# A change to a kernel

A Trainium2 kernel in Tile for eight cores. Each change is traced through the code before it is run; then its result is given, and at the end why.

## The inputs

From the reference program:

~~~python
kernel_name = 'mk_flamingo_gated_d1_seqx_r4_1cbab5'
~~~

The reference program's inputs, by name, type and shape, before any split over the cores:

~~~text
x: bfloat16 [2, 1024, 256]
ctx_1024: bfloat16 [2, 64, 256]
g_xattn: bfloat16 [1]
g_ffn: bfloat16 [1]
L0_xattn_Wq: bfloat16 [256, 1024]
L0_xattn_Wk: bfloat16 [256, 1024]
L0_xattn_Wv: bfloat16 [256, 1024]
L0_xattn_Wo: bfloat16 [1024, 256]
L0_xattn_bo: bfloat16 [256]
L0_ffn_gate_w: bfloat16 [256, 8]
L0_ffn_w1: bfloat16 [8, 256, 1024]
L0_ffn_b1: bfloat16 [8, 1024]
L0_ffn_w2: bfloat16 [8, 1024, 256]
L0_ffn_b2: bfloat16 [8, 256]
~~~

## The kernel

This version passes the check below.

~~~python
from contextlib import ExitStack
from concourse import mybir
import concourse.bass as bass
from concourse.libnrt import CoreAddress, get_dma_mask_from_physical, logical_to_physical_core_id
from concourse.masks import make_identity
BF = mybir.dt.bfloat16
F32 = mybir.dt.float32
U32 = mybir.dt.uint32
AF = mybir.ActivationFunctionType
ALU = mybir.AluOpType
AX = mybir.AxisListType
WF = 768
def input_shard_spec():
    return {"x": ("core_a", ("core_b", "hbm"), None), "ctx_1024": ("core_a", None, None)}
def nth_engine(mask, n):
    return [1 << i for i in range(16) if mask >> i & 1][n]
def kernel(tc, ins, outs):
    nc = tc.nc
    V, S, P, T = nc.vector, nc.scalar, nc.gpsimd, nc.tensor
    with (
        tc.sbuf_pool(name="sb", bufs=1) as sb,
        tc.psum_pool(name="ps", bufs=8) as ps,
        nc.allow_low_precision(reason="bf16 probabilities and residual"),
        tc.manual_schedule(),
        ExitStack() as stack,
    ):
        n_ps = [0]
        def bank(dt=F32):
            n_ps[0] += 1
            return ps.tile([128, 512 if dt == F32 else 1024], dt, tag="bank", name=f"bank{n_ps[0]}")
        def tile(shape, dt, name):
            return sb.tile(shape, dt, name=name)
        xt = tile([128, 2, 256], BF, "xt")
        ctx = tile([64, 256], BF, "ctx")
        wq = tile([128, 2, 1024], BF, "wq")
        wk = tile([128, 2, 1024], BF, "wk")
        wv = tile([128, 2, 1024], BF, "wv")
        wo = tile([128, 8, 256], BF, "wo")
        qsrc = ins["L0_xattn_Wq"].rearrange("(c p) f -> p c f", p=128)
        nc.sync.dma_start(out=xt[:], in_=ins["x"].rearrange("o (t p) d -> p (o t) d", p=128))
        S.dma_start(out=ctx[:], in_=ins["ctx_1024"].rearrange("o k d -> (o k) d"))
        nc.sync.dma_start(out=wk[:], in_=ins["L0_xattn_Wk"].rearrange("(c p) f -> p c f", p=128))
        nc.sync.dma_start(out=wq[:, :, 0:512], in_=qsrc[:, :, 0:512])
        nc.sync.dma_start(out=wq[:, :, 512:1024], in_=qsrc[:, :, 512:1024])
        gx = tile([128, 2], BF, "gx")
        nc.sync.dma_start(out=gx[:, 0:1], in_=ins["g_xattn"][:].unsqueeze(0).broadcast_to([128, 1]))
        nc.sync.dma_start(out=wv[:], in_=ins["L0_xattn_Wv"].rearrange("(c p) f -> p c f", p=128))
        nc.sync.dma_start(out=wo[:], in_=ins["L0_xattn_Wo"].rearrange("(c p) f -> p c f", p=128))
        nc.sync.dma_start(out=gx[:, 1:2], in_=ins["g_ffn"][:].unsqueeze(0).broadcast_to([128, 1]))
        bo = tile([128, 256], BF, "bo")
        nc.sync.dma_start(out=bo[:], in_=ins["L0_xattn_bo"][:].unsqueeze(0).broadcast_to([128, 256]))
        gate = tile([128, 2, 8], BF, "gate")
        nc.sync.dma_start(out=gate[:], in_=ins["L0_ffn_gate_w"].rearrange("(c p) e -> p c e", p=128))
        b1r = tile([64, 128], BF, "b1r")
        nc.sync.dma_start(out=b1r[:], in_=ins["L0_ffn_b1"].rearrange("e (j p) -> (e j) p", p=128))
        w1p = tile([128, 8, 2, WF], BF, "w1p")
        for e in range(8):
            nc.sync.dma_start(
                out=w1p[:, e], in_=ins["L0_ffn_w1"][e].rearrange("(c p) f -> p c f", p=128)[:, :, 0:WF]
            )
        b2b = tile([128, 8, 256], BF, "b2b")
        nc.sync.dma_start(out=b2b[:], in_=ins["L0_ffn_b2"][:].unsqueeze(0).broadcast_to([128, 8, 256]))
        warm = tile([128, 512], BF, "warm")
        V.memset(warm[:], 0.0)
        ones = tile([1, 128], BF, "ones")
        V.memset(ones[:], 1.0)
        onesf = tile([1, 128], F32, "onesf")
        V.memset(onesf[:], 1.0)
        eps = tile([128, 1], F32, "eps")
        V.memset(eps[:], 1e-5)
        ind2 = tile([128, 2], BF, "ind2")
        V.memset(ind2[:], 0.0)
        V.memset(ind2[0:64, 0:1], 1.0)
        V.memset(ind2[64:128, 1:2], 1.0)
        onesq = tile([128, 128], BF, "onesq")
        V.memset(onesq[:], 1.0 / 256.0)
        mone = tile([128, 2], F32, "mone")
        V.memset(mone[:], -1.0)
        ident = tile([128, 128], BF, "ident")
        make_identity(nc, ident[:])
        ktb = tile([128, 8, 128], BF, "ktb")
        P.memset(ktb[:], 0.0)
        vtb = tile([128, 8, 128], BF, "vtb")
        P.memset(vtb[:], 0.0)
        pieces = [(0, slice(0, 256)), (1, slice(0, 128)), (1, slice(128, 256))]
        yall = [tile([128, 7, 256], BF, f"yall{t}") for t in range(2)]
        for piece in yall:
            P.memset(piece[:], 0.0)
        lall = tile([1, 4, 8], F32, "lall")
        cc = stack.enter_context(
            tc.collective(
                replica_groups=[list(range(8))], shared_outs=[lall[:, 0:3, :], *(piece[:] for piece in yall)], sems=1 + len(pieces)
            )
        )
        recv = cc.sems
        S.preload_act_table_set("natural_log_exp_and_others")
        def dummies(n):
            w = bank()
            for _ in range(n):
                T.matmul(w[:], lhsT=warm[:, 0:128], rhs=warm[:], start=True, stop=True)
        dummies(5)
        st1 = tile([128, 2, 6], F32, "st1")
        mv1 = tile([128, 2, 2], F32, "mv1")
        ln1 = tile([128, 2], F32, "ln1")
        rs1 = tile([128, 2], F32, "rs1")
        xn = tile([128, 2, 256], BF, "xn")
        xnT = tile([128, 2, 256], BF, "xnT")
        for t in range(2):
            V.bn_stats(out=st1[:, t, :], in_=xt[:, t, :])
            V.bn_aggr(out=mv1[:, t, :], in_=st1[:, t, :])
            S.activation(out=ln1[:, t : t + 1], in_=mv1[:, t, 1:2], func=AF.Ln, bias=eps[:])
            S.activation(out=rs1[:, t : t + 1], in_=ln1[:, t : t + 1], func=AF.Exp, scale=-0.5)
        ctxT = tile([128, 2, 64], BF, "ctxT")
        tp = bank(BF)
        for c in range(2):
            T.transpose(tp[:, c * 64 : (c + 1) * 64], ctx[:, c * 128 : (c + 1) * 128], ident[0:64, 0:64])
        S.copy(ctxT[:].rearrange("p c k -> p (c k)"), tp[:, 0:128])
        dummies(2)
        for t in range(2):
            V.tensor_scalar(
                xn[:, t, :], xt[:, t, :], mv1[:, t, 0:1], rs1[:, t : t + 1], op0=ALU.subtract, op1=ALU.mult
            )
        for t in range(2):
            tp = bank(BF)
            for c in range(2):
                T.transpose(tp[:, c * 128 : (c + 1) * 128], xn[:, t, c * 128 : (c + 1) * 128], ident[:])
            V.tensor_copy(xnT[:, :, t * 128 : (t + 1) * 128], tp[:, 0:256].rearrange("p (c k) -> p c k", c=2))
        def ctx_proj(w):
            b = bank()
            for j in range(8):
                for c in range(2):
                    T.matmul(
                        b[:, j * 64 : (j + 1) * 64],
                        lhsT=w[:, c, j * 128 : (j + 1) * 128],
                        rhs=ctxT[:, c, :],
                        start=(c == 0),
                        stop=(c == 1),
                    )
            return b[:].rearrange("p (j k) -> p j k", j=8)
        kb = ctx_proj(wk)
        k_top = S.mul(ktb[0:64, :, 0:64], kb[0:64], 0.125)
        k_bot = V.tensor_scalar(ktb[64:128, :, 64:128], kb[64:128], 0.125, None, op0=ALU.mult)
        tc.declare_no_dep(k_bot.ins, k_top.ins, reason="disjoint partitions")
        qT = tile([128, 8, 256], BF, "qT")
        for g in range(4):
            b = bank()
            for jj in range(2):
                j = 2 * g + jj
                for c in range(2):
                    T.matmul(
                        b[:, jj * 256 : (jj + 1) * 256],
                        lhsT=wq[:, c, j * 128 : (j + 1) * 128],
                        rhs=xnT[:, c, :],
                        start=(c == 0),
                        stop=(c == 1),
                    )
            dst = qT[:, 2 * g : 2 * g + 2, :].rearrange("p j k -> p (j k)")
            if g == 1:
                V.tensor_copy(dst, b[:])
            else:
                S.copy(dst, b[:])
        def tok(t):
            return slice(t * 128, (t + 1) * 128)
        nmx = tile([128, 2, 16], BF, "nmx")
        rcx = tile([128, 2, 16], BF, "rcx")
        et = tile([128, 2, 8, 128], BF, "et")
        pT = tile([128, 2, 8, 128], BF, "pT")
        vwo = tile([128, 8, 256], BF, "vwo")
        sT = {}
        def per_key(src, t, h):
            return src[:, t, h : h + 1].broadcast_to([128, 64])
        def js(hf):
            return slice(hf * 4, hf * 4 + 4)
        def row_max(t, hf):
            b = bank()
            for jj in range(4):
                j = hf * 4 + jj
                T.matmul(b[:, jj * 128 : (jj + 1) * 128], lhsT=qT[:, j, tok(t)], rhs=ktb[:, j, :], start=True, stop=True)
            V.tensor_reduce(
                out=nmx[:, t, hf * 8 : hf * 8 + 8],
                in_=b[:].rearrange("p (h k) -> p h k", h=8),
                axis=AX.X,
                op=ALU.max,
                negate=True,
            )
        def scores_T(t, hf):
            b = sT[t, hf] = bank()
            for jj in range(4):
                T.matmul(
                    b[:, jj * 128 : (jj + 1) * 128],
                    lhsT=ktb[:, hf * 4 + jj, :],
                    rhs=qT[:, hf * 4 + jj, tok(t)],
                    start=(jj == 0),
                    stop=False,
                    skip_group_check=True,
                )
        def exps(t, hf):
            b = sT[t, hf]
            for jj in range(4):
                for hh in range(2):
                    T.matmul(
                        b[hh * 64 : hh * 64 + 64, jj * 128 : (jj + 1) * 128],
                        lhsT=per_key(nmx, t, 8 * hf + 2 * jj + hh),
                        rhs=ident[:],
                        start=False,
                        stop=True,
                        skip_group_check=True,
                    )
            S.activation(out=et[:, t, js(hf)].rearrange("p j k -> p (j k)"), in_=b[:], func=AF.Exp)
        def sums(t, hf):
            b = bank()
            for jj in range(4):
                T.matmul(b[:, 2 * jj : 2 * jj + 2], lhsT=et[:, t, hf * 4 + jj, :], rhs=ind2[:], start=True, stop=True)
            V.reciprocal(rcx[:, t, hf * 8 : hf * 8 + 8], b[:, 0:8])
        def probs(t, hf):
            b = bank(BF)
            for jj in range(4):
                for hh in range(2):
                    T.transpose(
                        b[hh * 64 : hh * 64 + 64, jj * 128 : (jj + 1) * 128],
                        per_key(rcx, t, 8 * hf + 2 * jj + hh),
                        ident[:],
                    )
            V.tensor_tensor(
                pT[:, t, js(hf)].rearrange("p j k -> p (j k)"),
                et[:, t, js(hf)].rearrange("p j k -> p (j k)"),
                b[:, 0:512],
                op=ALU.mult,
            )
        def vwo_group(q, copy):
            b = bank()
            for jj in range(2):
                j = 2 * q + jj
                T.matmul(b[:, jj * 256 : (jj + 1) * 256], lhsT=vtb[:, j, :], rhs=wo[:, j, :], start=True, stop=True)
            copy(vwo[:, 2 * q : 2 * q + 2, :].rearrange("p j k -> p (j k)"), b[:])
        g2 = tile([128, 2], F32, "g2")
        tg = tile([128, 2], F32, "tg")
        xb = tile([128, 2, 256], BF, "xb")
        tgbo = tile([128, 256], BF, "tgbo")
        def tanh_gate(i):
            c = slice(i, i + 1)
            P.tensor_scalar(g2[:, c], gx[:, c], 2.0, 80.0, op0=ALU.mult, op1=ALU.min)
            S.activation(out=g2[:, c], in_=g2[:, c], func=AF.Exp)
            P.tensor_scalar(g2[:, c], g2[:, c], 1.0, None, op0=ALU.add)
            P.tensor_tensor(tg[:, c], g2[:, c], mone[:, c], op=ALU.pow)
            P.tensor_scalar(tg[:, c], tg[:, c], -2.0, 1.0, op0=ALU.mult, op1=ALU.add)
        row_max(0, 0)
        scores_T(0, 0)
        row_max(1, 0)
        scores_T(1, 0)
        row_max(0, 1)
        tanh_gate(0)
        row_max(1, 1)
        exps(0, 0)
        vb = ctx_proj(wv)
        v_top = S.copy(vtb[0:64, :, 0:64], vb[0:64])
        v_bot = V.tensor_copy(vtb[64:128, :, 64:128], vb[64:128])
        tc.declare_no_dep(v_bot.ins, v_top.ins, reason="disjoint partitions")
        P.tensor_scalar(tgbo[:], bo[:], tg[:, 0:1], None, op0=ALU.mult)
        for t in range(2):
            P.tensor_tensor(xb[:, t, :], tgbo[:], xt[:, t, :], op=ALU.add)
        exps(1, 0)
        scores_T(0, 1)
        exps(0, 1)
        sums(0, 0)
        scores_T(1, 1)
        exps(1, 1)
        sums(1, 0)
        sums(0, 1)
        probs(0, 0)
        vwo_group(0, V.tensor_copy)
        vwo_group(1, S.copy)
        probs(1, 0)
        obank = [bank(), bank()]
        def attn_out(t, hf):
            for j in range(hf * 4, hf * 4 + 4):
                T.matmul(obank[t][:, 0:256], lhsT=pT[:, t, j, :], rhs=vwo[:, j, :], start=(j == 0), stop=(j == 7))
        sums(1, 1)
        probs(0, 1)
        vwo_group(2, S.copy)
        probs(1, 1)
        vwo_group(3, S.copy)
        tanh_gate(1)
        attn_out(0, 0)
        attn_out(0, 1)
        gb = bank()
        for c in range(2):
            T.matmul(gb[:, 0:8], lhsT=onesq[:], rhs=gate[:, c, :], start=(c == 0), stop=(c == 1))
        gatec = tile([128, 2, 8], BF, "gatec")
        V.tensor_tensor(gatec[:], gate[:], gb[:, 0:8].unsqueeze(1).broadcast_to([128, 2, 8]), op=ALU.subtract)
        attn_out(1, 0)
        attn_out(1, 1)
        x2 = tile([128, 2, 256], BF, "x2")
        st2 = tile([128, 2, 6], F32, "st2")
        mv2 = tile([128, 2, 2], F32, "mv2")
        ln2 = tile([128, 2], F32, "ln2")
        rs2 = tile([128, 2], F32, "rs2")
        def fillers(a, b):
            w = bank()
            for e in range(a, b):
                T.matmul(w[:], lhsT=w1p[:, e, 0, 0:128], rhs=warm[:], start=True, stop=True)
        x2n = tile([128, 2, 256], BF, "x2n")
        x2nT = tile([128, 2, 256], BF, "x2nT")
        x2T = tile([128, 2, 256], BF, "x2T")
        z = tile([128, 2, 8], F32, "z")
        def transposed(src, t, dst, copy):
            tp = bank(BF)
            for c in range(2):
                T.transpose(tp[:, c * 128 : (c + 1) * 128], src[:, t, c * 128 : (c + 1) * 128], ident[:])
            copy(dst[:, :, tok(t)], tp[:, 0:256].rearrange("p (c k) -> p c k", c=2))
        def ln2_apply(t):
            V.tensor_scalar(
                x2n[:, t, :], x2[:, t, :], mv2[:, t, 0:1], rs2[:, t : t + 1], op0=ALU.subtract, op1=ALU.mult
            )
        zb = [None, None]
        def residual(t):
            V.scalar_tensor_tensor(x2[:, t, :], obank[t][:, 0:256], tg[:, 0:1], xb[:, t, :], op0=ALU.mult, op1=ALU.add)
        def stats(t):
            V.bn_stats(out=st2[:, t, :], in_=x2[:, t, :])
        def rstd(t):
            V.bn_aggr(out=mv2[:, t, :], in_=st2[:, t, :])
            S.activation(out=ln2[:, t : t + 1], in_=mv2[:, t, 1:2], func=AF.Ln, bias=eps[:])
            S.activation(out=rs2[:, t : t + 1], in_=ln2[:, t : t + 1], func=AF.Exp, scale=-0.5)
        def logits(t):
            zb[t] = bank()
            for c in range(2):
                T.matmul(zb[t][:, 0:8], lhsT=x2T[:, c, tok(t)], rhs=gatec[:, c, :], start=(c == 0), stop=(c == 1))
        def z_out(t):
            V.tensor_scalar(z[:, t, :], zb[t][:, 0:8], 1.0 / 1024.0, None, op0=ALU.mult)
        residual(0)
        stats(0)
        transposed(x2, 0, x2T, S.copy)
        residual(1)
        rstd(0)
        stats(1)
        logits(0)
        transposed(x2, 1, x2T, S.copy)
        fillers(0, 2)
        rstd(1)
        logits(1)
        fillers(2, 3)
        z_out(0)
        z_out(1)
        S.preload_act_table(AF.Gelu)
        lg = bank()
        for t in range(2):
            T.matmul(lg[0:1, 0:8], lhsT=rs2[:, t : t + 1], rhs=z[:, t, :], start=(t == 0), stop=(t == 1))
        ln2_apply(0)
        V.tensor_copy(lall[:, 3, :], lg[0:1, 0:8])
        tp1 = bank(BF)
        T.transpose(tp1[:, 0:64], b1r[:], ident[0:64, 0:64])
        b1T = tile([128, 64], F32, "b1T")
        S.copy(b1T[:], tp1[:, 0:64])
        for arm in tc.SwitchCoreId([mybir.EngineType.Pool], n=128):
            rank = arm.logical % 8
            sends = []
            for slot in range(3):
                peer = rank // 4 * 4 + (rank - 1 - slot) % 4
                phys = logical_to_physical_core_id(arm.logical - rank + peer, arm.node_id_4)
                mask = get_dma_mask_from_physical(arm.pa.phys, phys)
                sends.append(
                    bass.RemoteDMATransfer(
                        dma_engine_mask=nth_engine(mask, slot),
                        srcs=[lall[:, 3, :]],
                        dsts=[
                            bass.Dst(
                                lall[:, slot, :],
                                rid=arm.pa.rid,
                                pnc=CoreAddress.from_physical(phys).pnc,
                                write_sem=recv[0].sem,
                            )
                        ],
                        alu_op=bass.HOSTGEN_ALU_COPY,
                    )
                )
            cc.remote_dma_fused(sends)
        cc.wait_inc(recv[0], 3, acquire=[lall[:, 0:3, :]])
        ln2_apply(1)
        transposed(x2n, 0, x2nT, S.copy)
        transposed(x2n, 1, x2nT, S.copy)
        fillers(3, 8)
        logit = tile([1, 8], F32, "logit")
        V.tensor_reduce(out=logit[:], in_=lall[:].rearrange("p r e -> p e r"), axis=AX.X, op=ALU.add)
        top = tile([1, 8], F32, "top")
        V.max(top[:], logit[:])
        idx = tile([1, 8], U32, "idx")
        V.max_index(idx[:], top[:], logit[:])
        def load_idx(eng, k):
            return nc.values_load(
                idx[0:1, k : k + 1],
                engines=(eng.engine,),
                min_val=0,
                max_val=7,
                skip_runtime_bounds_check_because="max_index over 8 values returns 0..7",
            )
        w1r = tile([128, 2, 2, 1024 - WF], BF, "w1r")
        w2s = tile([128, 2, 8, 256], BF, "w2s")
        es = []
        def load_w2(k):
            nc.sync.dma_start(
                out=w2s[:, k], in_=ins["L0_ffn_w2"][bass.ds(es[k], 1)].rearrange("o (c p) f -> p (o c) f", p=128)
            )
        def load_w1(k):
            nc.sync.dma_start(
                out=w1r[:, k],
                in_=ins["L0_ffn_w1"][bass.ds(es[k], 1)].rearrange("o (c p) f -> p (o c) f", p=128)[:, :, WF:1024],
            )
        es.append(load_idx(nc.sync, 0))
        load_w2(0)
        load_w1(0)
        es.append(load_idx(nc.sync, 1))
        load_w1(1)
        load_w2(1)
        b1s = tile([128, 2, 8], F32, "b1s")
        ev = []
        for k in range(2):
            ev.append(load_idx(V, k))
            V.tensor_copy(b1s[:, k, :], b1T[:, bass.ds(ev[k] * 8, 8)])
        d = tile([1, 1], F32, "d")
        V.tensor_sub(d[:], top[:, 0:1], top[:, 1:2])
        th = tile([1, 1], F32, "th")
        S.activation(out=th[:], in_=d[:], func=AF.Tanh, scale=0.5)
        cw1 = tile([1, 2], F32, "cw1")
        V.tensor_scalar(cw1[:, 0:1], th[:], 0.5, 0.5, op0=ALU.mult, op1=ALU.add)
        V.tensor_scalar(cw1[:, 1:2], th[:], -0.5, 0.5, op0=ALU.mult, op1=ALU.add)
        hT = tile([128, 2, 8, 256], BF, "hT")
        ep = []
        cw = tile([128, 2], F32, "cw")
        x2b = tile([128, 2, 256], F32, "x2b")
        def ffn1(k, g):
            b = bank()
            for jj in range(2):
                j = 2 * g + jj
                for c in range(2):
                    if j * 128 < WF:
                        w = w1p[:, bass.ds(ep[k], 1), c, j * 128 : (j + 1) * 128].rearrange("p o f -> p (o f)")
                    else:
                        w = w1r[:, k, c, j * 128 - WF : (j + 1) * 128 - WF]
                    T.matmul(b[:, jj * 256 : (jj + 1) * 256], lhsT=w, rhs=x2nT[:, c, :], start=(c == 0), stop=(c == 1))
            if g != 1:
                for jj in range(2):
                    j = 2 * g + jj
                    S.activation(
                        out=hT[:, k, j, :], in_=b[:, jj * 256 : (jj + 1) * 256], func=AF.Gelu, bias=b1s[:, k, j : j + 1]
                    )
            else:
                pre = tile([128, 2, 256], F32, f"pre{k}{g}")
                V.tensor_tensor(
                    pre[:],
                    b[:].rearrange("p (j k) -> p j k", j=2),
                    b1s[:, k, 2 * g : 2 * g + 2].unsqueeze(2).broadcast_to([128, 2, 256]),
                    op=ALU.add,
                )
                S.activation(out=hT[:, k, 2 * g : 2 * g + 2, :], in_=pre[:], func=AF.Gelu)
        for k in range(2):
            ep.append(load_idx(T, k))
            for g in range(3):
                ffn1(k, g)
        cb = bank()
        T.matmul(cb[:, 0:2], lhsT=onesf[:], rhs=cw1[:], start=True, stop=True)
        V.tensor_scalar(cw[:], cb[:, 0:2], tg[:, 1:2], None, op0=ALU.mult)
        def add_b2(t):
            for k in range(2):
                V.scalar_tensor_tensor(
                    x2b[:, t, :],
                    b2b[:, bass.ds(ev[k], 1), :].rearrange("p o f -> p (o f)"),
                    cw[:, k : k + 1],
                    x2[:, t, :] if k == 0 else x2b[:, t, :],
                    op0=ALU.mult,
                    op1=ALU.add,
                )
        acc = tile([128, 2, 256], F32, "acc")
        y = [tile([128, cols.stop - cols.start], BF, f"y{i}") for i, (_, cols) in enumerate(pieces)]
        fb = {(i, k): bank() for i in range(3) for k in range(2)}
        done = dict.fromkeys(fb, 0)
        def ffn2(i, k, js):
            t, cols = pieces[i]
            b = fb[i, k][:, 0 : cols.stop - cols.start]
            for j in js:
                n = done[i, k]
                T.matmul(b, lhsT=hT[:, k, j, tok(t)], rhs=w2s[:, k, j, cols], start=(n == 0), stop=(n == 7))
                done[i, k] = n + 1
            if done[i, k] == 8:
                V.scalar_tensor_tensor(
                    acc[:, t, cols] if k == 0 else y[i][:],
                    b,
                    cw[:, k : k + 1],
                    x2b[:, t, cols] if k == 0 else acc[:, t, cols],
                    op0=ALU.mult,
                    op1=ALU.add,
                )
        ffn2(0, 0, range(6))
        add_b2(0)
        add_b2(1)
        for k in range(2):
            ffn1(k, 3)
        ffn2(1, 0, range(6))
        ffn2(2, 0, range(6))
        ffn2(0, 0, (6, 7))
        ffn2(0, 1, range(8))
        for i in (1, 2):
            ffn2(i, 0, (6, 7))
            ffn2(i, 1, range(8))
        total = {}
        for arm in tc.SwitchCoreId([mybir.EngineType.Pool], n=128):
            rank = arm.logical % 8
            root = logical_to_physical_core_id(arm.logical - rank, arm.node_id_4)
            if rank:
                to = CoreAddress.from_physical(root)
                for i in range(3):
                    cc.remote_dma(
                        yall[pieces[i][0]][:, rank - 1, pieces[i][1]],
                        y[i][:],
                        remote_sem=recv[1 + i],
                        pid=to.pnc,
                        routing_id=arm.pa.rid,
                        dma_engine_mask=get_dma_mask_from_physical(arm.pa.phys, root),
                    )
            else:
                peers = [logical_to_physical_core_id(arm.logical + r, arm.node_id_4) for r in range(1, 8)]
                n_inc = sum(get_dma_mask_from_physical(p, arm.pa.phys).bit_count() for p in peers)
                for i in range(3):
                    cc.wait_inc(recv[1 + i], n_inc, acquire=[yall[pieces[i][0]][:]])
        odst = outs[0].rearrange("b (r t p) d -> p (b r) t d", p=128, t=2)
        for i, (t, cols) in enumerate(pieces):
            S.dma_start(out=odst[:, 0, t, cols], in_=y[i][:])
        for t in range(2):
            nc.sync.dma_start(out=odst[:, 1:8, t, :], in_=yall[t][:])
~~~

## The check

Each version is built for the chip and then run in the instruction-level simulator with its race detector on. The run must end, and the outputs must be finite and agree with the reference within bounds. A version can fail by a data race, a semaphore race, a deadlock, NaN or inf, wrong values, a read of memory that it has not written, or a refusal by the build. The simulator fills memory that was never written with NaN and refuses most reads of bytes that still belong to an earlier tile. Tile gives a tile its slot at its first write; tiles of one tag take their slots in the order in which the code first writes them, while other ready work may be reordered; a deadlock over slots is found when the kernel is built. The race detector takes semaphore waits and drains, with what follows from them, as order. Queue order serves between TensorE's matmuls and transposes, except in the row-tile case below; on another engine it does not order a compute instruction's write after an earlier compute instruction's read, whatever the distance. It also counts as data races, when nothing orders them, two engines on one PSUM bank and 32-partition quadrant, reads included; two matmuls from different row tiles of one tiling mode into one bank and quadrant; and two Pool instructions in which different Q7 cores both read or both write the same 16 partitions, the cores being counted from each operand's start partition. A wait on an engine's compute instruction covers its earlier compute instructions. Most reads of SBUF or PSUM bytes last written under another tensor's name are refused, padding included.

## Change 1, to the kernel above

~~~diff
--- before.py
+++ after.py
@@ -78,10 +78,6 @@
         V.memset(mone[:], -1.0)
         ident = tile([128, 128], BF, "ident")
         make_identity(nc, ident[:])
-        ktb = tile([128, 8, 128], BF, "ktb")
-        P.memset(ktb[:], 0.0)
-        vtb = tile([128, 8, 128], BF, "vtb")
-        P.memset(vtb[:], 0.0)
         pieces = [(0, slice(0, 256)), (1, slice(0, 128)), (1, slice(128, 256))]
         yall = [tile([128, 7, 256], BF, f"yall{t}") for t in range(2)]
         for piece in yall:
@@ -138,11 +134,12 @@
                     )
             return b[:].rearrange("p (j k) -> p j k", j=8)
         kb = ctx_proj(wk)
-        k_top = S.mul(ktb[0:64, :, 0:64], kb[0:64], 0.125)
-        k_bot = V.tensor_scalar(ktb[64:128, :, 64:128], kb[64:128], 0.125, None, op0=ALU.mult)
-        tc.declare_no_dep(k_bot.ins, k_top.ins, reason="disjoint partitions")
+        kT = tile([128, 8, 64], BF, "kT")
+        S.mul(kT[:, 0:4, :], kb[:, 0:4, :], 0.125)
+        V.tensor_scalar(kT[:, 4:8, :], kb[:, 4:8, :], 0.125, None, op0=ALU.mult)
+        vT = tile([128, 8, 64], BF, "vT")
         qT = tile([128, 8, 256], BF, "qT")
-        for g in range(4):
+        def q_proj(g, copy):
             b = bank()
             for jj in range(2):
                 j = 2 * g + jj
@@ -154,85 +151,116 @@
                         start=(c == 0),
                         stop=(c == 1),
                     )
-            dst = qT[:, 2 * g : 2 * g + 2, :].rearrange("p j k -> p (j k)")
-            if g == 1:
-                V.tensor_copy(dst, b[:])
-            else:
-                S.copy(dst, b[:])
+            copy(qT[:, 2 * g : 2 * g + 2, :].rearrange("p j k -> p (j k)"), b[:])
         def tok(t):
             return slice(t * 128, (t + 1) * 128)
-        nmx = tile([128, 2, 16], BF, "nmx")
-        rcx = tile([128, 2, 16], BF, "rcx")
-        et = tile([128, 2, 8, 128], BF, "et")
-        pT = tile([128, 2, 8, 128], BF, "pT")
-        vwo = tile([128, 8, 256], BF, "vwo")
+        def half(h):
+            return slice(h * 64, (h + 1) * 64)
+        nmx = tile([128, 2, 2, 2, 4], BF, "nmx")
+        rcx = tile([128, 2, 2, 2, 2, 2], BF, "rcx")
+        et = tile([128, 2, 2, 2, 256], BF, "et")
+        pT = tile([128, 2, 2, 2, 256], BF, "pT")
+        vwo = tile([128, 2, 2, 2, 256], BF, "vwo")
         sT = {}
-        def per_key(src, t, h):
-            return src[:, t, h : h + 1].broadcast_to([128, 64])
-        def js(hf):
-            return slice(hf * 4, hf * 4 + 4)
-        def row_max(t, hf):
+        def per_key(column):
+            return column.broadcast_to([64, 64])
+        def row_max(u):
+            b = [bank(), bank()]
+            for t in range(2):
+                for jj in range(4):
+                    for par in range(2):
+                        T.matmul(
+                            b[par][:, (t * 4 + jj) * 64 : (t * 4 + jj + 1) * 64],
+                            lhsT=qT[half(par), 4 * u + jj, tok(t)],
+                            rhs=kT[half(par), 4 * u + jj, :],
+                            start=True,
+                            stop=True,
+                        )
+            for par in range(2):
+                V.tensor_reduce(
+                    out=nmx[:, par, u].rearrange("p t j -> p (t j)"),
+                    in_=b[par][:].rearrange("p (h k) -> p h k", h=8),
+                    axis=AX.X,
+                    op=ALU.max,
+                    negate=True,
+                )
+        def scores_T(u):
+            b = sT[u] = [bank(), bank()]
+            for i in range(2):
+                for s in range(2):
+                    j = 4 * u + 2 * s + i
+                    for par in range(2):
+                        T.matmul(
+                            b[s][half(par ^ s), i * 256 : (i + 1) * 256],
+                            lhsT=kT[half(par), j, :],
+                            rhs=qT[half(par), j, :],
+                            start=(i == 0),
+                            stop=False,
+                            skip_group_check=True,
+                        )
+        def exps(u):
+            b = sT[u]
+            for i in range(2):
+                for t in range(2):
+                    for r in range(2):
+                        for s in range(2):
+                            q = r ^ s
+                            for pos in range(2):
+                                T.matmul(
+                                    b[s][half(pos), i * 256 + t * 128 + q * 64 : i * 256 + t * 128 + q * 64 + 64],
+                                    lhsT=per_key(nmx[half(q), pos ^ s, u, t, 2 * s + i : 2 * s + i + 1]),
+                                    rhs=ident[half(q), half(q)],
+                                    start=False,
+                                    stop=True,
+                                    skip_group_check=True,
+                                )
+            for s in range(2):
+                S.activation(out=et[:, u, s].rearrange("p i k -> p (i k)"), in_=b[s][:], func=AF.Exp)
+        def sums(u):
             b = bank()
-            for jj in range(4):
-                j = hf * 4 + jj
-                T.matmul(b[:, jj * 128 : (jj + 1) * 128], lhsT=qT[:, j, tok(t)], rhs=ktb[:, j, :], start=True, stop=True)
-            V.tensor_reduce(
-                out=nmx[:, t, hf * 8 : hf * 8 + 8],
-                in_=b[:].rearrange("p (h k) -> p h k", h=8),
-                axis=AX.X,
-                op=ALU.max,
-                negate=True,
-            )
-        def scores_T(t, hf):
-            b = sT[t, hf] = bank()
-            for jj in range(4):
-                T.matmul(
-                    b[:, jj * 128 : (jj + 1) * 128],
-                    lhsT=ktb[:, hf * 4 + jj, :],
-                    rhs=qT[:, hf * 4 + jj, tok(t)],
-                    start=(jj == 0),
-                    stop=False,
-                    skip_group_check=True,
+            for s in range(2):
+                for t in range(2):
+                    for i in range(2):
+                        n = (s * 2 + t) * 2 + i
+                        T.matmul(
+                            b[:, 2 * n : 2 * n + 2], lhsT=et[:, u, s, i, tok(t)], rhs=ind2[:], start=True, stop=True
+                        )
+            V.reciprocal(rcx[:, u].rearrange("p s t i h -> p (s t i h)"), b[:, 0:16])
+        def probs(u):
+            b = [bank(BF), bank(BF)]
+            for i in range(2):
+                for t in range(2):
+                    for r in range(2):
+                        for s in range(2):
+                            q = r ^ s
+                            for pos in range(2):
+                                T.transpose(
+                                    b[s][half(pos), i * 256 + t * 128 + q * 64 : i * 256 + t * 128 + q * 64 + 64],
+                                    per_key(rcx[half(q), u, s, t, i, pos : pos + 1]),
+                                    ident[half(q), half(q)],
+                                )
+            for s in range(2):
+                V.tensor_tensor(
+                    pT[:, u, s].rearrange("p i k -> p (i k)"),
+                    et[:, u, s].rearrange("p i k -> p (i k)"),
+                    b[s][:, 0:512],
+                    op=ALU.mult,
                 )
-        def exps(t, hf):
-            b = sT[t, hf]
-            for jj in range(4):
-                for hh in range(2):
-                    T.matmul(
-                        b[hh * 64 : hh * 64 + 64, jj * 128 : (jj + 1) * 128],
-                        lhsT=per_key(nmx, t, 8 * hf + 2 * jj + hh),
-                        rhs=ident[:],
-                        start=False,
-                        stop=True,
-                        skip_group_check=True,
-                    )
-            S.activation(out=et[:, t, js(hf)].rearrange("p j k -> p (j k)"), in_=b[:], func=AF.Exp)
-        def sums(t, hf):
-            b = bank()
-            for jj in range(4):
-                T.matmul(b[:, 2 * jj : 2 * jj + 2], lhsT=et[:, t, hf * 4 + jj, :], rhs=ind2[:], start=True, stop=True)
-            V.reciprocal(rcx[:, t, hf * 8 : hf * 8 + 8], b[:, 0:8])
-        def probs(t, hf):
-            b = bank(BF)
-            for jj in range(4):
-                for hh in range(2):
-                    T.transpose(
-                        b[hh * 64 : hh * 64 + 64, jj * 128 : (jj + 1) * 128],
-                        per_key(rcx, t, 8 * hf + 2 * jj + hh),
-                        ident[:],
-                    )
-            V.tensor_tensor(
-                pT[:, t, js(hf)].rearrange("p j k -> p (j k)"),
-                et[:, t, js(hf)].rearrange("p j k -> p (j k)"),
-                b[:, 0:512],
-                op=ALU.mult,
-            )
-        def vwo_group(q, copy):
-            b = bank()
-            for jj in range(2):
-                j = 2 * q + jj
-                T.matmul(b[:, jj * 256 : (jj + 1) * 256], lhsT=vtb[:, j, :], rhs=wo[:, j, :], start=True, stop=True)
-            copy(vwo[:, 2 * q : 2 * q + 2, :].rearrange("p j k -> p (j k)"), b[:])
+        def vwo_half(u, copies):
+            b = [bank(), bank()]
+            for i in range(2):
+                for s in range(2):
+                    j = 4 * u + 2 * s + i
+                    for par in range(2):
+                        T.matmul(
+                            b[s][half(par ^ s), i * 256 : (i + 1) * 256],
+                            lhsT=vT[half(par), j, :],
+                            rhs=wo[half(par), j, :],
+                            start=True,
+                            stop=True,
+                        )
+            for s in range(2):
+                copies[s](vwo[:, u, s].rearrange("p i k -> p (i k)"), b[s][:])
         g2 = tile([128, 2], F32, "g2")
         tg = tile([128, 2], F32, "tg")
         xb = tile([128, 2, 256], BF, "xb")
@@ -244,51 +272,50 @@
             P.tensor_scalar(g2[:, c], g2[:, c], 1.0, None, op0=ALU.add)
             P.tensor_tensor(tg[:, c], g2[:, c], mone[:, c], op=ALU.pow)
             P.tensor_scalar(tg[:, c], tg[:, c], -2.0, 1.0, op0=ALU.mult, op1=ALU.add)
-        row_max(0, 0)
-        scores_T(0, 0)
-        row_max(1, 0)
-        scores_T(1, 0)
-        row_max(0, 1)
+        q_proj(0, S.copy)
+        q_proj(1, V.tensor_copy)
+        row_max(0)
+        scores_T(0)
+        q_proj(2, S.copy)
+        q_proj(3, S.copy)
+        row_max(1)
+        scores_T(1)
         tanh_gate(0)
-        row_max(1, 1)
-        exps(0, 0)
+        exps(0)
         vb = ctx_proj(wv)
-        v_top = S.copy(vtb[0:64, :, 0:64], vb[0:64])
-        v_bot = V.tensor_copy(vtb[64:128, :, 64:128], vb[64:128])
-        tc.declare_no_dep(v_bot.ins, v_top.ins, reason="disjoint partitions")
+        S.copy(vT[:, 0:4, :], vb[:, 0:4, :])
+        V.tensor_copy(vT[:, 4:8, :], vb[:, 4:8, :])
         P.tensor_scalar(tgbo[:], bo[:], tg[:, 0:1], None, op0=ALU.mult)
         for t in range(2):
             P.tensor_tensor(xb[:, t, :], tgbo[:], xt[:, t, :], op=ALU.add)
-        exps(1, 0)
-        scores_T(0, 1)
-        exps(0, 1)
-        sums(0, 0)
-        scores_T(1, 1)
-        exps(1, 1)
-        sums(1, 0)
-        sums(0, 1)
-        probs(0, 0)
-        vwo_group(0, V.tensor_copy)
-        vwo_group(1, S.copy)
-        probs(1, 0)
+        exps(1)
+        sums(0)
+        vwo_half(0, (S.copy, S.copy))
+        probs(0)
         obank = [bank(), bank()]
-        def attn_out(t, hf):
-            for j in range(hf * 4, hf * 4 + 4):
-                T.matmul(obank[t][:, 0:256], lhsT=pT[:, t, j, :], rhs=vwo[:, j, :], start=(j == 0), stop=(j == 7))
-        sums(1, 1)
-        probs(0, 1)
-        vwo_group(2, S.copy)
-        probs(1, 1)
-        vwo_group(3, S.copy)
+        def attn_out(t, u):
+            for s in range(2):
+                for i in range(2):
+                    n = (u * 2 + s) * 2 + i
+                    T.matmul(
+                        obank[t][:, 0:256],
+                        lhsT=pT[:, u, s, i, tok(t)],
+                        rhs=vwo[:, u, s, i, :],
+                        start=(n == 0),
+                        stop=(n == 7),
+                    )
+        sums(1)
+        vwo_half(1, (S.copy, S.copy))
+        probs(1)
+        attn_out(0, 0)
+        attn_out(1, 0)
         tanh_gate(1)
-        attn_out(0, 0)
         attn_out(0, 1)
         gb = bank()
         for c in range(2):
             T.matmul(gb[:, 0:8], lhsT=onesq[:], rhs=gate[:, c, :], start=(c == 0), stop=(c == 1))
         gatec = tile([128, 2, 8], BF, "gatec")
         V.tensor_tensor(gatec[:], gate[:], gb[:, 0:8].unsqueeze(1).broadcast_to([128, 2, 8]), op=ALU.subtract)
-        attn_out(1, 0)
         attn_out(1, 1)
         x2 = tile([128, 2, 256], BF, "x2")
         st2 = tile([128, 2, 6], F32, "st2")
~~~

### Trace

1. The diff, hunk by hunk.
 - Setup: `ktb`, `vtb` and their two `P.memset` calls go.
 - K projection: new `kT` and `vT`, `[128, 8, 64]` BF; the scaled copy out of `kb` is split by j (0:4 on Scalar, 4:8 on Vector) instead of by partitions, and `declare_no_dep` goes.
 - `q_proj(g, copy)` replaces the loop over g.
 - `nmx`, `rcx`, `et`, `pT`, `vwo` get new layouts.
 - `row_max(u)`, `scores_T(u)`, `exps(u)`, `probs(u)` and `vwo_half(u)` use two tiles of tag "bank" each, with 64-row operands; `sums(u)` uses one.
 - The call order changes, and `attn_out` indexes by (u, s, i).

2. Initialisation. The zeros of `ktb` and `vtb` were needed because the 128-row contraction spanned both heads. The new operands are `kT[half(par), j, :]` and `vT[half(par), j, :]`. `kT[:, 0:4, :]` and `kT[:, 4:8, :]` are both written, on all 128 partitions, and `vT` likewise from `vb`. No unwritten byte is read.

3. Two engines on the `kb` bank. `S.mul(kT[:, 0:4, :], kb[:, 0:4, :], 0.125)` and the Vector `tensor_scalar` on `kb[:, 4:8, :]` now read the same bank and the same four quadrants. Does anything order them? The hint that removed the dependency is gone, and Tile serialises two engines on one bank of one tensor. The same holds for `vb`. This suspicion closes.

4. `row_max`. Output is `b[par][:, ...]`, 128 partitions, from `qT[half(par), ...]`, K = 64, M = 128. For par = 0 the operands start at partition 0 (row tile 0) and go to `b[0]`; for par = 1 they start at 64 and go to `b[1]`. Columns are (t*4+jj)*64: 0, 64, ..., 448. Each bank sees a single row tile. Each product is complete, so `start=True` each time harms nothing. The reduce writes 8 values into `nmx[:, par, u]`, two t by four j.

5. `scores_T(0)`. K = 64, M = 64, N = 256.
 - s=0: par 0 goes to `b[0][0:64]`, par 1 to `b[0][64:128]`.
 - s=1: par 0 goes to `b[1][64:128]`, par 1 to `b[1][0:64]`.
 - i=1 repeats the same pairs in columns 256:512.
 Each (bank, half) gets one row tile: (0, low) row 0, (0, high) row 64, (1, low) row 64, (1, high) row 0. With `start=(i == 0)`, i=0 clears the half's bits over the whole bank, and i=1 finds columns 256:512 clear and overwrites. The Trainium skill's page "PSUM — Partial Sum Buffer" states this clearing by bank and quadrant. The scheme is sound here.

6. Meaning of the layouts. At (s, pos) sits head parity pos ^ s of j = 4u+2s+i. `exps` takes `nmx[half(q), pos ^ s, u, t, 2*s+i]`, which is that head's negated maximum for the tokens of half q, and writes columns i*256 + t*128 + q*64. For u=0, i=1, t=1, s=1, q=0 that is columns 384:448, tokens 128..191 of j=3, index 3 of `nmx`. Correct. `sums` gives n = (s*2+t)*2+i, columns 2n and 2n+1 for the two halves through `ind2`; `rcx` is flattened in the order s, t, i, h, and `probs` reads `rcx[half(q), u, s, t, i, pos : pos+1]`. It matches. `vwo_half` writes half(par ^ s), the same permutation, so the `attn_out` contraction pairs the right rows; n runs 0..7, with one start and one stop per `obank[t]`. Values are right if the writes land.

7. Row tiles in `exps`. The deciding lines are `b[s][half(pos), ...]`, `lhsT=per_key(nmx[half(q), ...])`, `rhs=ident[half(q), half(q)]` and `q = r ^ s`. First trip, i=0, t=0:
 - r=0, s=0: q=0, pos 0 and 1: rows 0..63 into `b[0]` low and high, columns 0:64.
 - r=0, s=1: q=1: rows 64..127 into `b[1]` low and high, columns 64:128.
 - r=1, s=0: q=1: rows 64..127 into `b[0]` low and high, columns 64:128.
 - r=1, s=1: q=0: rows 0..63 into `b[1]` low and high, columns 0:64.
 So `b[0]` low receives row tile 0 at r=0 and row tile 64 at r=1, in the same bank and quadrants, at disjoint columns. A middle trip (i=0, t=1) and the last (i=1, t=1) repeat this at offsets 128 and 384. The 64x64 tiling mode is the same throughout.

8. Does anything order these pairs? Both are TensorE matmuls. Between r=0 s=0 and r=1 s=0 stand only the two r=0 s=1 matmuls, in row tile 64, with no wait and no full-array matmul. The r=1 s=0 pos 0 matmul follows r=0 s=1 pos 0 in its own PE tile by queue order, but that predecessor is itself in row tile 64 and is not ordered after row tile 0's write. The `nmx` wait was met before the first matmul and says nothing about this pair. The check says that queue order does not serve across row tiles. The PSUM page says that different row tiles cannot access one bank at once and that software must synchronise them; its measurements show an error, or silently wrong sums, for such pairs. Tile gives two TensorE instructions queue order only, and one PSUM tile here is shared by both row tiles. The suspicion does not close.

9. The same pattern against `scores_T`: `b[0]` low was written by row tile 0, then `exps` with q=1 adds to it from row tile 64. For u=0 a wait on Scalar's copies of q2 and q3 lies between, so that pair may be ordered; step 8 does not depend on it.

10. `probs` repeats the pattern: `T.transpose(b[s][half(pos), ...], per_key(rcx[half(q), ...]), ident[half(q), half(q)])`, with both q into each bank half and no wait between. `vwo_half` is clean: each (s, half) has a single par, as in step 5.

11. Slots. "bank" has 8. Written in order: q0, q1, two row_max, two sT(0), q2, q3, two row_max, two sT(1), vb. sT(0) is held until `exps(0)`; from sT(0) through sT(1) eight tiles are written, and vb and `sums(0)` come after `exps(0)` in code order. `obank` is first written in `attn_out`, after `probs(1)`; `gb` and one transpose bank follow before residual(1). No cycle appears.

12. Operand legality: the 64-row operands start at 0 or 64, matching output starts at 0 or 64; bf16 transposes write 64 contiguous even columns; `b[:, 0:16]` fits `rcx[:, u]`, 2*2*2*2 = 16. Nothing for the build to refuse is visible.

13. Weighing. Layout, initialisation, slots and Scalar/Vector bank sharing close. The unordered row-tile pair in `exps(0)` is fixed by program text, present on every schedule, and precedes the one in `probs(0)`. The forecast is a data race in PSUM between TensorE matmuls of row tiles 0 and 64.

Verdict before the run: it fails with a data race (chance of passing: 9 in 100).

### Result

The version failed with a data race.

~~~text
concourse.bass_interp.WorkerRaceCondition: Worker process crashed during simulation: 1 (exit code 1), 2 (exit code 1), 3 (exit code 1), 4 (exit code 1), 5 (exit code 1), 6 (exit code 1), 7 (exit code 1), 8 (exit code 1)
Worker 1 raised bass_rust.PsumBankConflict: PSUM bank conflict (core 0): PE WRITE(bank11_266) and the earlier PE WRITE(bank11_266) both use PSUM bank 1, partitions 0-31, and nothing orders them: the earlier instruction is PE instruction #188 and engine PE is only synchronized with PE instructions through #138. PSUM collision: two Tensor Engine matmuls from different row tiles (stationary operands at SBUF partitions 0 and 64, tiling mode 64x64) write the same PSUM bank quadrant (partitions 0-63 and 0-63) without ordering. The PE array runs different row tiles of one tiling mode concurrently; on [cut]
Prior Instruction I-323 :  PE Matmult out=[dt.float32@bank11_266_set:[[512, 64], [1, 64]]] in=[dt.bfloat16@ident_151_set:[[128, 64], [1, 64]], dt.bfloat16@nmx_225_set:[[32, 64], [0, 64]]] start_tensor_calc=False stop_tensor_calc=True tile_size=(64, 64) tile_position=(0, 0) ldweights=False  layer=timed_kernel
Current Instruction I-327 :  PE Matmult out=[dt.float32@bank11_266_set+64:[[512, 64], [1, 64]]] in=[dt.bfloat16@ident_151_set+8256:[[128, 64], [1, 64]], dt.bfloat16@nmx_225_set+2048:[[32, 64], [0, 64]]] start_tensor_calc=False stop_tensor_calc=True tile_size=(64, 64) tile_position=(64, 0) ldweights=False  layer=timed_kernel
Prior Instruction Traceback:
File "kernel.py", line 284, in kernel
exps(0)
File "kernel.py", line 209, in exps
T.matmul(
~~~

## Trying a fix

Steps 7 and 8 found it. I-323 (r=0, s=0, pos=0; position (0, 0), #188) and I-327 (r=1, s=0, pos=0; position (64, 0)) share bank11 without ordering; synchronisation reaches only #138. Step 10's pairs in `probs` need the same cure: one row tile per write. The message is cut.

~~~diff
--- before.py
+++ after.py
@@ -164,5 +164,5 @@
         sT = {}
         def per_key(column):
-            return column.broadcast_to([64, 64])
+            return column.broadcast_to([128, 64])
         def row_max(u):
             b = [bank(), bank()]
@@ -203,16 +203,14 @@
             for i in range(2):
                 for t in range(2):
-                    for r in range(2):
-                        for s in range(2):
-                            q = r ^ s
-                            for pos in range(2):
-                                T.matmul(
-                                    b[s][half(pos), i * 256 + t * 128 + q * 64 : i * 256 + t * 128 + q * 64 + 64],
-                                    lhsT=per_key(nmx[half(q), pos ^ s, u, t, 2 * s + i : 2 * s + i + 1]),
-                                    rhs=ident[half(q), half(q)],
-                                    start=False,
-                                    stop=True,
-                                    skip_group_check=True,
-                                )
+                    for s in range(2):
+                        for pos in range(2):
+                            T.matmul(
+                                b[s][half(pos), i * 256 + t * 128 : i * 256 + t * 128 + 128],
+                                lhsT=per_key(nmx[:, pos ^ s, u, t, 2 * s + i : 2 * s + i + 1]),
+                                rhs=ident[:],
+                                start=False,
+                                stop=True,
+                                skip_group_check=True,
+                            )
             for s in range(2):
                 S.activation(out=et[:, u, s].rearrange("p i k -> p (i k)"), in_=b[s][:], func=AF.Exp)
@@ -231,13 +229,11 @@
             for i in range(2):
                 for t in range(2):
-                    for r in range(2):
-                        for s in range(2):
-                            q = r ^ s
-                            for pos in range(2):
-                                T.transpose(
-                                    b[s][half(pos), i * 256 + t * 128 + q * 64 : i * 256 + t * 128 + q * 64 + 64],
-                                    per_key(rcx[half(q), u, s, t, i, pos : pos + 1]),
-                                    ident[half(q), half(q)],
-                                )
+                    for s in range(2):
+                        for pos in range(2):
+                            T.transpose(
+                                b[s][half(pos), i * 256 + t * 128 : i * 256 + t * 128 + 128],
+                                per_key(rcx[:, u, s, t, i, pos : pos + 1]),
+                                ident[:],
+                            )
             for s in range(2):
                 V.tensor_tensor(
~~~

Each write in `exps` and `probs` now contracts all 128 rows, so no second row tile of its mode reaches the bank. One 128-column write replaces two of 64, with the same values, and the tile count stays. The packed 64-row products remain. The risk is the pairing of `scores_T` writes with `exps` writes in one bank; their modes differ, so the stated rule should not object. Later code has not yet run in the check, which leaves some doubt. Chance of passing: 87 in 100.

The patched version passed the check.

The pass confirms that full-row contractions in `exps` cure the race and that the reordered code has no other reported fault; the patched version was not run on a chip. No ordering wait is added. Given up are the 64-row contractions and concurrent row tiles in `exps` and `probs`, while `row_max`, `scores_T` and `vwo_half` keep theirs. The `probs` hunk was not tested alone, so its need is not proven by a run.

## Why change 1 failed

The check's own rule decides: queue order does not serve between TensorE instructions in different row tiles of one mode on one bank and quadrant, and disjoint columns do not help. Before the change, `rhs=ident[:]` and 128-row `per_key` operands kept these writes in a single row tile.

A chip could be harmed too: the Trainium skill's page "PSUM — Partial Sum Buffer" reports error 1004 for such writes at 4 or more fp32 columns, and these write 64.

The trace in hindsight. Steps 7 and 8 decided the case.

The bank order in step 11 recounts: `sT[0]` is banks 11 and 12, eight before `vb` at 19 and `sums(0)` at 20.

Step 10's second fault in `probs` was not reached by the failing run, and the patched version removes it. Step 9's doubt was not reported at u=0: the pos=1 matmul of r=0, s=0 wrote from row tile 0 into the half that `scores_T(0)` had written from row tile 64, and ran before the reported matmul. At u=1 the failing run did not reach it. In the patched version it no longer arises, since `exps` contracts 128 rows and so is in another tiling mode than `scores_T`; the pass agrees.

To carry over. When a TensorE contraction is split into smaller row tiles, list for each PSUM bank and quadrant which row tiles of each tiling mode write it. Writes from different row tiles of one mode into one bank and quadrant need an order beyond queue order, such as a wait between them, even at disjoint columns. Otherwise keep them in one row tile, as the patch does, or give each row tile its own bank.
